# A change to a kernel

A Trainium2 kernel in raw Bass. Each change is traced through the code before it is run; then its result is given, and at the end why.

## The inputs

The reference program's inputs, by name, type and shape:

~~~text
x: float32 [3125, 32]
src: int32 [53125]
dst: int32 [53125]
edge_attr_10: float32 [53125, 10]
edge_attr_16: float32 [53125, 16]
edge_attr_3: float32 [53125, 3]
edge_weight: float32 [53125]
edge_weight1: float32 [53125, 1]
L0_gnn_W1m: float32 [80, 64]
L0_gnn_b1m: float32 [64]
L0_gnn_W2m: float32 [64, 32]
L0_gnn_b2m: float32 [32]
L0_gnn_W1u: float32 [64, 64]
L0_gnn_b1u: float32 [64]
L0_gnn_W2u: float32 [64, 32]
L0_gnn_b2u: float32 [32]
L1_gnn_Wl: float32 [3, 32, 256]
L1_gnn_bl: float32 [3, 256]
L1_gnn_Wr: float32 [3, 32, 256]
L1_gnn_br: float32 [3, 256]
L1_gnn_att: float32 [3, 8, 32]
L1_gnn_conv_bias: float32 [3, 32]
L1_gnn_bn_gamma: float32 [3, 32]
L1_gnn_bn_beta: float32 [3, 32]
L2_gnn_W1: float32 [10, 16]
L2_gnn_W2: float32 [16, 896]
L3_gnn_W1: float32 [3, 32, 32]
L3_gnn_bias1: float32 [32]
L3_gnn_gamma1: float32 [32]
L3_gnn_beta1: float32 [32]
L3_gnn_W2: float32 [3, 32, 32]
L3_gnn_bias2: float32 [32]
L3_gnn_gamma2: float32 [32]
L3_gnn_beta2: float32 [32]
~~~

## The kernel

This version passes the check below. Parts that the changes do not touch are left out, as marked.

~~~python
import concourse.bass as bass
from concourse import mybir
from concourse.alu_op_type import AluOpType as ALU
from contextlib import ExitStack
import itertools
import numpy as np
F32, I32, BF16, U8, F16 = mybir.dt.float32, mybir.dt.int32, mybir.dt.bfloat16, mybir.dt.uint8, mybir.dt.float16
ACT = mybir.ActivationFunctionType
AX = mybir.AxisListType
N, D, E = 3125, 32, 53125
PN, BN = 125, 25
R, J, W = 16, 1, 128
Q, G = 4, 4
C = -(-E // (R * W))
RW = C * W
EP = R * RW
T = R * J
FW = G * W
H = 8
DS = D + H
# ... lines 21 to 24 left out
EPS = 1e-5
# ... lines 26 to 28 left out
NB = G1 * G2
def went(n, back=0):
    return n + 1 + CREDIT - back
def after(eng, sem, count):
    if count > 0:
        eng.wait_ge(sem, count)
class Mem:
    pass
class Step:
# ... lines 38 to 48 left out
    def sb(self, name, shape, dt=F32):
        return self.stack.enter_context(self.nc.sbuf_tensor(f"{self.name}_{name}", shape, dt))
    def ps(self, name, shape, dt=F32):
        return self.stack.enter_context(self.nc.psum_tensor(f"{self.name}_ps_{name}", shape, dt))
    def sems(self, *names):
        made = {n: self.nc.alloc_semaphore(f"{self.name}_{n}") for n in names}
        self.semaphores += made.values()
        return made
    def block(self):
        return self.stack.enter_context(self.nc.Block())
def allocate(nc, ctx, a):
    m = Mem()
    def sb(name, shape, dt):
        return ctx.enter_context(nc.sbuf_tensor(name, shape, dt))
    m.ident = sb("ident", [128, 128], F32)
    m.keep = sb("keep", [128, G, RW], U8)
    m.src = sb("src_ids", [128, (C + 2) * T], I32)
    m.ew = sb("edge_weight_sb", [128, C * T], F32)
    m.first = sb("first_edge", [128, BN], I32)
    m.last = sb("last_edge", [128, BN], I32)
    m.some = sb("some_edges", [PN, BN], F32)
    m.cross_t = sb("crosses", [R - 1, BN, PN], F32)
    m.range_dst = sb("range_dst", [R, 1], I32)
    m.x = sb("x_nodes", [PN, BN * D], F32)
# ... lines 73 to 79 stand in the diff
    m.wide = nc.dram_tensor("node_wide_table", [N, DS], F32).ap()
    m.sums = nc.dram_tensor("sums_dram", [EP, D], F32).ap()
    m.sums_chunks = m.sums.rearrange("(c p r) f -> c p (r f)", c=C, r=R)
    by_chunk = m.starts[0:EP, :].rearrange("(c p r) f -> c p r f", c=C, r=R)
    m.starts_chunks, m.own_chunks = by_chunk[..., 0:D], by_chunk[..., D:DS]
# ... lines 85 to 91 left out
    return m
def link(eng, sem, count, ins):
# ... lines 94 to 106 stand in the diff
        hi = sb("dst_hi", [128, C * T], F32)
        lo = sb("dst_lo", [128, C * T], F32)
# ... lines 109 to 116 left out
        oh_hi = sb("oh_hi", [128, 2, T, PN], BF16)
        oh_lo = sb("oh_lo", [128, 2, T, BN], BF16)
        zeros = sb("zeros", [128, SR * DS // (128 * ZD)], F32)
# ... lines 120 to 130 left out
        ps_t = st.ps("cross", [R - 1, 2, 4, 128], F32)
        groups = [list(range(b, min(b + 4, BN))) for b in range(0, BN, 4)]
# ... lines 133 to 142 stand in the diff
                after(sp, s["keep_made"], g - 1)
                for q in range(Q):
# ... lines 145 to 147 left out
            sp.wait_ge(s["zero_made"], 1)
            blank = m.starts.rearrange("(p z a) b -> p z (a b)", p=128, z=ZD)
# ... lines 150 to 156 stand in the diff
            pool.memset(m.ident[:, :], 0.0).then_inc(s["prep"], 1)
            pool.memset(upper[:, :], 1.0).then_inc(s["prep"], 1)
# ... lines 159 to 166 left out
            pool.affine_select(out=upper[:, :], in_=upper[:, :], compare_op=ALU.is_gt, fill=0.0, base=0,
                               pattern=[[1, PN]], channel_multiplier=-1).then_inc(s["consts_made"], 1)
# ... lines 169 to 181 stand in the diff
            dve.tensor_copy(node[:, :], node_i[:, :])
            dve.tensor_copy(bound[:, :], bound_i[:, :])
            dve.tensor_copy(m.groups[:, :], groups_i[:, :])
            step(dve.tensor_copy(m.place[:, :], place_i[:, :]))
            step(dve.tensor_scalar(m.place[:, :], m.place[:, :], 1.0 / D, 0.499, ALU.mult, ALU.subtract))
            step(dve.tensor_scalar(m.place[:, :], m.place[:, :], ROUND, None, ALU.add))
            step(dve.tensor_scalar(m.place[:, :], m.place[:, :], ROUND, None, ALU.subtract))
            step(dve.tensor_reduce(m.stack[:, :], m.ident[:, :].rearrange("p (u f) -> p f u", f=D), AX.X, ALU.add))
            step(dve.memset(m.last[:, :], 0))
            step(dve.tensor_copy(dstf[:, :], dst[:, :]))
            step(dve.tensor_scalar(hi[:, :], dstf[:, :], 1.0 / BN, 0.48, ALU.mult, ALU.subtract))
            step(dve.tensor_scalar(hi[:, :], hi[:, :], ROUND, None, ALU.add))
            step(dve.tensor_scalar(hi[:, :], hi[:, :], ROUND, None, ALU.subtract))
# ... lines 195 to 224 left out
            dve.tensor_tensor(cross[:, :, :], cross[:, :, :], cross2[:, :, :], ALU.mult).then_inc(s["crosses_made"], 1)
# ... lines 226 to 238 left out
            for t, bs in enumerate(groups):
                dve.wait_ge(s["crosses_turned"], t + 1)
                dve.tensor_copy(m.cross_t[:, bs[0]:bs[-1] + 1, :], ps_t[:, t % 2, 0:len(bs), 0:PN]).then_inc(s["crosses_copied"], 1)
        @block.tensor
        def _(pe):
# ... lines 244 to 247 left out
            with pe.Fori(0, HALF) as i:
                for k in range(2):
                    pe.wait_ge(s["onehots_made"], went(i * 2 + k))
                    for t in range(T):
# ... lines 252 to 257 left out
            pe.wait_ge(s["crosses_made"], 1)
            for t, bs in enumerate(groups):
                after(pe, s["crosses_copied"], t - 1)
                for x, b in enumerate(bs):
                    last = pe.transpose(ps_t[:, t % 2, x, 0:PN], cross[:, b, :], m.ident[0:PN, 0:PN])
                last.then_inc(s["crosses_turned"], 1)
def links_step(nc, m):
# ... lines 265 to 271 stand in the diff
        ps_t = [st.ps(f"t{v}", [128, len(BLOCKS), W]) for v in range(3)]
        block = st.block()
        @block.vector
        def _(dve):
            n = [0]
            def step(ins):
                link(dve, s["chain"], n, ins)
            def order(to, v):
                for g in range(G):
                    last = dve.tensor_copy(to[:, :].rearrange("p (c q g) -> p c q g", q=Q, g=G)[:, :, :, g],
                                           v.rearrange("p (c g q) -> p c g q", q=Q, g=G)[:, :, g, :])
                last.then_inc(s["ordered"], 1)
# ... lines 284 to 291 left out
            step(dve.tensor_scalar(grp[:, :], grp[:, :], ROUND, None, ALU.subtract))
            order(by_q[1], grp[:, :])
            step(dve.scalar_tensor_tensor(src[:, :], grp[:, :], -float(G2), src[:, :], ALU.mult, ALU.add))
            order(by_q[2], src[:, :])
            for v in range(3):
                dve.wait_ge(s["turned"], v + 1)
                full = C * T // 128
                dve.tensor_copy(turned[v][:, 0:full, :], ps_t[v][:, 0:full, :])
                dve.tensor_copy(turned[v][0:BLOCKS[-1][1], full, :], ps_t[v][0:BLOCKS[-1][1], full, :]).then_inc(s["copied"], 1)
        @block.tensor
        def _(pe):
            for v in range(3):
                pe.wait_ge(s["ordered"], v + 1)
# ... lines 305 to 310 stand in the diff
                rows = to.rearrange("c q (g w) -> (c q g) w", w=W)
                sp.wait_ge(s["copied"], v + 1)
                for b, (first, size) in enumerate(BLOCKS):
                    sp.dma_start(rows[first:first + size, :], turned[v][0:size, b, :]).then_inc(s["stored"], 16)
            sp.wait_ge(s["stored"], 16 * 3 * len(BLOCKS))
def norm_step(nc, m, name):
    with Step(nc, name) as st:
        s = st.sems("chain", "var_ready", "std_ready")
        tmp = st.sb("tmp", [PN, BN * D])
        mean = st.sb("mean", [PN, BN])
        var = st.sb("var", [PN, BN])
        block = st.block()
        @block.vector
        def _(dve):
            n = [0]
            def step(ins):
                link(dve, s["chain"], n, ins)
            x3 = m.x[:, :].rearrange("p (b f) -> p b f", f=D)
            t3 = tmp[:, :].rearrange("p (b f) -> p b f", f=D)
            o3 = m.h[:, :].rearrange("p (b f) -> p b f", f=D)
# ... lines 331 to 335 left out
            dve.tensor_scalar(var[:, :], var[:, :], 1.0 / D, EPS, ALU.mult, ALU.add).then_inc(s["var_ready"], 1)
            dve.wait_ge(s["std_ready"], 1)
# ... lines 338 to 341 left out
        def _(act):
            act.wait_ge(s["var_ready"], 1)
            act.activation(var[:, :], var[:, :], ACT.Sqrt).then_inc(s["std_ready"], 1)
PERIOD = 4
def publish_step(nc, m, name):
    with Step(nc, name) as st:
        s = st.sems("rows_ready", "table_stored", "rows_scattered", "border_rows", "border_stored")
        border = st.sb("border", [R, DS])
        block = st.block()
        @block.vector
        def _(dve):
            dve.tensor_copy(m.h_self[0:PN, :, 0:D], m.h[:, :].rearrange("p (b f) -> p b f", f=D)).then_inc(s["rows_ready"], 1)
        @block.sync
        def _(sp):
            sp.dma_start(m.table.rearrange("(p b) f -> p (b f)", b=BN), m.h[:, :]).then_inc(s["table_stored"], 16)
            sp.wait_ge(s["rows_ready"], 1)
            sp.dma_start(m.wide.rearrange("(p b) f -> p (b f)", b=BN), m.h_self[0:PN, :, :].rearrange("p b f -> p (b f)"))\
              .then_inc(s["table_stored"], 16)
            sp.wait_ge(s["table_stored"], 32)
            sp.wait_ge(s["rows_scattered"], 16 * BN)
            sp.wait_ge(s["border_rows"], 16)
            sp.dma_start(m.starts[0:R, :], border[:, :]).then_inc(s["border_stored"], 16)
            sp.wait_ge(s["border_stored"], 16)
        @block.gpsimd
        def _(pool):
            pool.wait_ge(s["rows_ready"], 1)
            for b in range(BN):
                pool.indirect_dma_start(m.starts, bass.IndirectOffsetOnAxis(ap=m.first[:, b:b + 1], axis=0),
                                        m.h_self[:, b, :], None).then_inc(s["rows_scattered"], 16)
            pool.wait_ge(s["table_stored"], 32)
            pool.indirect_dma_start(border[:, :], None, m.wide,
                                    bass.IndirectOffsetOnAxis(ap=m.range_dst[:, 0:1], axis=0))\
                .then_inc(s["border_rows"], 16)
            pool.wait_ge(s["border_rows"], 16)
def collect_step(nc, m, name, sums, rows, to=None):
    with Step(nc, name) as st:
        s = st.sems("chain", "border_loaded", "border_added", "rows_gathered")
        edge = st.sb("edge", [R - 1, D])
        ps_e = st.ps("edge", [PN, 2, 16, D])
        block = st.block()
        @block.sync
        def _(sp):
            sp.dma_start(edge[:, :], sums[EP - R:EP - 1, 0:D]).then_inc(s["border_loaded"], 16)
        @block.tensor
        def _(pe):
            pe.wait_ge(s["border_loaded"], 16)
            for b in range(BN):
                last = pe.matmul(ps_e[:, b // 16, b % 16, :], m.cross_t[:, b, :], edge[:, :], start=True, stop=True)
            last.then_inc(s["border_added"], 1)
        @block.gpsimd
        def _(pool):
            for b in range(BN):
                pool.indirect_dma_start(rows[:, b, :], None, sums,
                                        bass.IndirectOffsetOnAxis(ap=m.last[:, b:b + 1], axis=0))\
                    .then_inc(s["rows_gathered"], 16)
            pool.wait_ge(s["rows_gathered"], 16 * BN)
        @block.vector
        def _(dve):
            n = [0]
            a3 = m.agg[:, :].rearrange("p (b f) -> p b f", f=D) if to is None else to
            dve.wait_ge(s["rows_gathered"], 16 * BN)
            dve.wait_ge(s["border_added"], 1)
            link(dve, s["chain"], n, dve.tensor_tensor(a3, rows[0:PN, :, 0:D], m.some[:, :].unsqueeze(2).broadcast_to([PN, BN, D]), ALU.mult))
            dve.tensor_tensor(a3[:, 0:16, :], a3[:, 0:16, :], ps_e[:, 0, :, :], ALU.add)
            link(dve, s["chain"], n, dve.tensor_tensor(a3[:, 16:BN, :], a3[:, 16:BN, :], ps_e[:, 1, 0:BN - 16, :], ALU.add))
def scan_groups(dve, m, to, new, before, c):
    for g in range(G):
        last = dve.tensor_tensor_scan(to[:, g, :], m.keep[:, g, c * W:(c + 1) * W], new[:, g, :], before[:, g, W - 1:W],
# ... lines 410 to 413 left out
        eng.sem_inc(s[n], CREDIT)
# ... lines 415 to 422 stand in the diff
        s = st.sems("w_zeroed", "w_loaded", "state_zeroed", *[f"src_rows{k}" for k in range(DEEP)],
# ... lines 424 to 432 stand in the diff
        hid = [sb(f"hid{k}", [128, 2, FW]) for k in range(2)]
# ... lines 434 to 441 left out
        table = sb("table", [PN, 3, NB * D], BF16)
# ... lines 443 to 448 left out
        ps_xs = ps("xs", [128, G, W])
# ... lines 450 to 453 left out
        block = st.block()
# ... lines 455 to 464 stand in the diff
            def load_links(n):
                c, q, k = PERIOD * (n // Q), n % Q, n % 2
                after(sp, s["mask_made"], (n - 1) * G1)
                sp.dma_start(grp[k][:, :], m.grp_n[c, q, :].partition_broadcast(PN)).then_inc(s[f"groups_loaded{k}"], 16)
                after(sp, s["selected"], n - 1)
# ... lines 470 to 476 stand in the diff
                sp.dma_start(w1d[32 * q:32 * q + 32, p, 64 * rr:64 * rr + 64], a.W1m[0:32, :]).then_inc(s["w_loaded"], 16)
                sp.dma_start(w1s[32 * q:32 * q + 32, p, 64 * rr:64 * rr + 64], a.W1m[32:64, :]).then_inc(s["w_loaded"], 16)
                sp.dma_start(w1e[16 * q:16 * q + 16, p, 64 * rr:64 * rr + 64], a.W1m[64:80, :]).then_inc(s["w_loaded"], 16)
                sp.dma_start(w2[64 * rr:64 * rr + 64, p, 32 * q:32 * q + 32], a.W2m).then_inc(s["w_loaded"], 16)
# ... lines 481 to 495 stand in the diff
                sp.wait_ge(s[f"sums_stored{k}"], 16 * HALF)
        @block.gpsimd
        def _(pool):
            pool.memset(w1s[:, :, :], 0.0)
# ... lines 500 to 512 stand in the diff
            for t in range(C + 2):
                if t < C:
                    act.wait_ge(s["src_turned"], t + 1)
                    after(act, s["u_made"], t - 1)
                    act.activation(xs[t % 2][:, :, :], ps_xs[:, :, :], ACT.Copy).then_inc(s["src_copied"], 1)
# ... lines 518 to 534 left out
        def _(pe):
            def pick(n, groups):
                for b in groups:
                    pe.wait_ge(s["mask_made"], n * G1 + b + 1)
                    if b == 0:
                        after(pe, s["selected"], n - 1)
                    for v in range(3):
                        last = pe.matmul(ps_p[n % 2][:, :], table[:, v, b * 128:(b + 1) * 128], mask[n % 2][b][:, :],
                                         start=(b == 0 and v == 0), stop=(b == G1 - 1 and v == 2))
                    if b == G1 - 1:
# ... lines 545 to 561 stand in the diff
                after(pe, s["dst_scanned"], c)
                for g in range(G):
# ... lines 564 to 610 left out
        def _(dve):
            n = [0]
            parts = [table[:, v, 0:BN * D] for v in range(3)]
            def make_masks(i):
                dve.wait_ge(s[f"groups_loaded{i % 2}"], 16 * (i // 2 + 1))
                after(dve, s["picked"], i - 1)
                for b in range(G1):
                    dve.tensor_scalar(mask[i % 2][b][:, :], grp[i % 2][:, :], m.groups[:, b:b + 1], None, ALU.is_equal)\
                       .then_inc(s["mask_made"], 1)
            def select(i):
                q, k = i % Q, i % 2
                dve.wait_ge(s[f"places_loaded{k}"], 16 * (i // 2 + 1))
                if i >= Q:
                    dve.wait_ge(s["src_turned"], PERIOD * (i // Q - 1) + 1)
                dve.wait_ge(s["picked"], i + 1)
                dve.scalar_tensor_tensor(prod[:, q, :], plc[k][:, :], m.place[:, 0:1], ps_p[k][:, :],
                                         ALU.is_equal, ALU.mult).then_inc(s["selected"], 1)
# ... lines 628 to 631 left out
            dve.tensor_tensor(parts[2], rest[:, :], parts[1], ALU.subtract).then_inc(s["table_made"], 1)
# ... lines 633 to 655 left out
def mp_update_step(nc, m):
    a = m.a
    GB = 4
    with Step(nc, "mp_update") as st:
        sb = st.sb
        ps = st.ps
        s = st.sems("w_loaded", "joined", "transposed", "copied", "hidden_made", "hidden_ready", "out_made", "added", "bias_added")
# ... lines 663 to 673 left out
        block = st.block()
        @block.sync
        def _(sp):
            sp.dma_start(w1[:, :], a.W1u).then_inc(s["w_loaded"], 16)
            sp.dma_start(w2[:, :], a.W2u).then_inc(s["w_loaded"], 16)
            sp.dma_start(b1[:, :], a.b1u.unsqueeze(1), allow_slow_non_contiguous=True).then_inc(s["w_loaded"], 16)
            sp.dma_start(b2[:, :], a.b2u.partition_broadcast(PN)).then_inc(s["w_loaded"], 16)
        @block.vector
        def _(dve):
            dve.tensor_copy(both[:, :, 0:D], m.h[:, :].rearrange("p (b f) -> p b f", f=D))
            dve.tensor_copy(both[:, :, D:2 * D], m.agg[:, :].rearrange("p (b f) -> p b f", f=D)).then_inc(s["joined"], 1)
            for g, bs in enumerate(groups):
                dve.wait_ge(s["transposed"], g + 1)
                dve.tensor_copy(bt[:, bs[0]:bs[-1] + 1, :], ps_t[:, g % 2, 0:len(bs), 0:PN]).then_inc(s["copied"], 1)
            dve.wait_ge(s["w_loaded"], 64)
            x3 = m.x[:, :].rearrange("p (b f) -> p b f", f=D)
            dve.tensor_tensor(x3, x3, b2[:, :].unsqueeze(1).broadcast_to([PN, BN, D]), ALU.add).then_inc(s["bias_added"], 1)
# ... lines 691 to 695 left out
        def _(act):
            act.wait_ge(s["w_loaded"], 64)
            for g, bs in enumerate(groups):
                act.wait_ge(s["hidden_made"], g + 1)
                act.activation(hid[:, bs[0]:bs[-1] + 1, :],
                               ps_h[:, g % 2, 0:len(bs) * PN].rearrange("p (b n) -> p b n", n=PN), ACT.Relu,
                               bias=b1[:, 0:1]).then_inc(s["hidden_ready"], 1)
        @block.tensor
        def _(pe):
            pe.wait_ge(s["joined"], 1)
            pe.wait_ge(s["w_loaded"], 64)
            for g, bs in enumerate(groups):
                if g >= 2:
                    pe.wait_ge(s["copied"], g - 1)
# ... lines 710 to 712 left out
                pe.wait_ge(s["copied"], g + 1)
# ... lines 714 to 728 left out
def bn_dve(dve, s, n, b, y, out, gamma, beta):
    y3 = y[:, :].rearrange("p (b f) -> p b f", f=D)
    o3 = out[:, :].rearrange("p (b f) -> p b f", f=D)
# ... lines 732 to 735 left out
        link(dve, s["chain"], n, dve.tensor_reduce(
            b["part"][:, 1, :], b["ps"][:, 1, 0:(BN - BA) * D].rearrange("p (b f) -> p f b", f=D), AX.X, ALU.add))
        link(dve, s["chain"], n, dve.tensor_tensor(to[:, :], b["part"][:, 0, :], b["part"][:, 1, :], ALU.add))
    over_nodes(1, b["mean"])
    link(dve, s["chain"], n, dve.tensor_tensor(y3, y3, b["mean"][:, :].unsqueeze(1).broadcast_to([PN, BN, D]), ALU.subtract))
    link(dve, s["chain"], n, dve.tensor_tensor(b["sq"][:, :], y[:, :], y[:, :], ALU.mult))
    over_nodes(2, b["rstd"])
    dve.tensor_scalar(b["rstd"][:, :], b["rstd"][:, :], EPS, None, ALU.add).then_inc(s["bn_var"], 1)
    dve.wait_ge(s["bn_std"], 1)
    link(dve, s["chain"], n, dve.reciprocal(b["rstd"][:, :], b["rstd"][:, :]))
    link(dve, s["chain"], n, dve.tensor_tensor(b["rstd"][:, :], b["rstd"][:, :], gamma[:, :], ALU.mult))
    link(dve, s["chain"], n, dve.tensor_tensor(y3, y3, b["rstd"][:, :].unsqueeze(1).broadcast_to([PN, BN, D]), ALU.mult))
    link(dve, s["chain"], n, dve.tensor_tensor(o3, y3, beta[:, :].unsqueeze(1).broadcast_to([PN, BN, D]), ALU.add))
# ... lines 749 to 754 left out
def bn_act(act, s, b):
    act.wait_ge(s["bn_var"], 1)
    act.activation(b["rstd"][:, :], b["rstd"][:, :], ACT.Sqrt).then_inc(s["bn_std"], 1)
PERIOD = 4
# ... lines 759 to 769 left out
    g.mean = st.sb("mean", [128, D])
# ... lines 771 to 775 left out
    g.rows = st.sb("rows", [128, BN, DS])
# ... lines 777 to 780 left out
def gat_prepare_step(nc, m, g):
    with Step(nc, "gat_prepare") as st:
        s = st.sems("ids_loaded", "chain", "flags_ready", "flags_small", "head_ready", "head_t_made")
# ... lines 784 to 788 left out
        block = st.block()
        @block.sync
        def _(sp):
            for r in range(R):
                sp.dma_start(run[H * r:H * r + H, :], m.a.dst_ext[r * RW:r * RW + RW + 2].partition_broadcast(H))\
                  .then_inc(s["ids_loaded"], 16)
# ... lines 795 to 797 left out
            def step(ins):
                link(dve, s["chain"], n, ins)
# ... lines 800 to 827 left out
        def _(pe):
            pe.wait_ge(s["head_ready"], 1)
            pe.transpose(ps_h[:, :], g.of_head[:, :], m.ident[:, :]).then_inc(s["head_t_made"], 1)
            pe.wait_ge(s["flags_ready"], 1)
            pe.matmul(ps_f[:, :, :], g.of_head[:, :], flags[:, :, :], start=True, stop=True).then_inc(s["flags_small"], 1)
def gat_scores_step(nc, m, g, layer):
    a = m.a
    DEEP = 3
    gathered = [c for c in range(C) if c % PERIOD]
    PICKS = Q * len(range(0, C, PERIOD))
    LEAD = Q + 1
    with Step(nc, f"gat_scores{layer}") as st:
        sb, ps = st.sb, st.ps
# ... lines 841 to 848 left out
        rows = [sb(f"rows{k}", [128, R, D]) for k in range(DEEP)]
# ... lines 850 to 872 left out
        border = sb("border", [R, DS])
        table = sb("table", [PN, 3, NB * D], BF16)
# ... lines 875 to 880 left out
        ps_xs = ps("xs", [128, G, W])
# ... lines 882 to 884 left out
        block = st.block()
        @block.sync
        def _(sp):
            def load(c):
                k = c % DEEP
                after(sp, s["own_turned"], c - DEEP + 1)
                sp.dma_start(starts[k][:, :, :], m.starts_chunks[c]).then_inc(s[f"starts_loaded{k}"], 16)
                sp.dma_start(begin[k][:, :, :], m.own_chunks[c]).then_inc(s[f"starts_loaded{k}"], 16)
# ... lines 893 to 1010 left out
        def _(pe):
# ... lines 1012 to 1065 left out
            def turn_nodes(v):
                after(pe, s["nodes_copied"], v)
                for j in range(-(-len(blocks[v]) // Q)):
                    size = min(Q, len(blocks[v]) - Q * j) * D
                    first = blocks[v][Q * j] * D
# ... lines 1071 to 1125 left out
        def _(dve):
            n = [0]
            def step(ins):
                link(dve, s["chain"], n, ins)
# ... lines 1130 to 1171 left out
            for half in range(2):
                for q in range(Q):
                    first = q * H + 4 * half
# ... lines 1175 to 1239 left out
        sb, ps = st.sb, st.ps
# ... lines 1241 to 1257 left out
        block = st.block()
        @block.tensor
        def _(pe):
            pe.wait_ge(s["ends_ready"], 1)
            pe.matmul(ps_e[:, :, :], g.of_head[:, :], ends[:, :, :], start=True, stop=True).then_inc(s["ends_small"], 1)
            pe.wait_ge(s["carry_ready"], 1)
            pe.matmul(ps_c[:, :, :], g.of_head_t[:, :], total[:, :, :], start=True, stop=True).then_inc(s["carry_made"], 1)
# ... lines 1265 to 1280 left out
            def step(ins):
                link(dve, s["chain"], n, ins)
# ... lines 1283 to 1331 left out
def gat_messages_step(nc, m, g, layer):
    a = m.a
    DEEP = 3
# ... lines 1335 to 1337 left out
    with Step(nc, f"gat_messages{layer}") as st:
        sb, ps = st.sb, st.ps
# ... lines 1340 to 1354 left out
        NT = 2 * Q
        NP = 2
        NV = NT - NP
        ITEMS = NT + 2
        wide = [sb(f"wide{k}", [128, FW]) for k in range(NP)]
        block = st.block()
# ... lines 1361 to 1381 left out
        def _(sp):
            def load(c):
                k = c % DEEP
                after(sp, s["y_made"], (c - DEEP + 1) * NT)
                sp.dma_start(xs[k][:, :, :].rearrange("p g w -> p (g w)"), g.values[c]).then_inc(s[f"values_loaded{k}"], 16)
# ... lines 1387 to 1416 left out
        def _(pe):
# ... lines 1418 to 1457 left out
            def sums(c):
                pe.wait_ge(s["scanned"], c + 1)
                free_slot(c + 1, NT + 1 if c + 1 < C else 0)
                to = slot(c + 1, NT + 1 if c + 1 < C else 0)
# ... lines 1462 to 1578 left out
        def _(pool):
            for c in range(C):
                for x, t in enumerate((2, 6)):
                    pool.wait_ge(s["spread_copied"], NP * c + x + 1)
                    pool.wait_ge(s["y_copied"], c * NT + t + 1)
                    after(pool, s["heads_added"], 2 * (c - 1) + x + 1)
                    pool.tensor_tensor(wx[t][:, :], wide[x][:, :], y[t][:, :], ALU.mult).then_inc(s["weighted_pool"], 1)
# ... lines 1586 to 1588 left out
        sb = st.sb
# ... lines 1590 to 1604 left out
        block = st.block()
        @block.sync
        def _(sp):
            for to, v in ((bl, a.bl), (cb, a.cb), (gamma, a.bng), (beta, a.bnb)):
                sp.dma_start(to[:, :], v[layer].partition_broadcast(PN)).then_inc(s["w_loaded"], 16)
            for h in range(4):
                sp.dma_start(wl[32 * h:32 * h + 32, :, :], a.Wl[layer].rearrange("d (t h f) -> h d t f", t=2, h=4)[h]).then_inc(s["w_loaded"], 16)
# ... lines 1612 to 1614 left out
            def step(ins):
                link(dve, s["chain"], n, ins)
# ... lines 1617 to 1668 left out
        def _(act):
            act.wait_ge(s["own_shifted"], 1)
            act.activation(alpha[:, :, :], alpha[:, :, :], ACT.Exp).then_inc(s["own_made"], 1)
            for k, bs in enumerate(PARTS):
                act.wait_ge(s["own_turned"], k + 1)
                after(act, s["own_used"], k - 1)
                act.activation(own_t[k % 2][:, 0:len(bs), :, :], ps_t[k % 2][:, 0:len(bs), :, :], ACT.Copy).then_inc(s["own_copied"], 1)
            bn_act(act, s, b)
# ... lines 1677 to 1693 left out
def equi_edges_step(nc, m):
    a = m.a
    DEEP = 3
# ... lines 1697 to 1700 left out
    with Step(nc, "equi_edges") as st:
        sb, ps = st.sb, st.ps
# ... lines 1703 to 1721 left out
        axis = sb("axis", [128, 3])
        one = sb("one", [128, 1])
        rows = [sb(f"rows{k}", [128, R, D]) for k in range(DEEP)]
# ... lines 1725 to 1734 left out
        act_t, normed = sb("acted", [128, FW]), sb("normed", [128, FW])
# ... lines 1736 to 1741 left out
        block = st.block()
# ... lines 1743 to 1757 left out
        def _(sp):
            def load_starts(c):
                k = c % DEEP
                after(sp, s["dst_turned"], c - DEEP + 1)
                sp.dma_start(starts[k][:, :, :], m.starts_chunks[c]).then_inc(s[f"starts_loaded{k}"], 16)
# ... lines 1763 to 1803 left out
        def _(pool):
            pool.memset(w1raw[:, :], 0.0).then_inc(s["w1_zeroed"], 1)
            for k in range(2):
                pool.memset(units[k][:, :, 0:8], 1.0).then_inc(s["ones_made"], 1)
            for c in range(C):
                after(pool, s["src_turned"], c - DEEP + 1)
                for r in range(R):
                    pool.indirect_dma_start(rows[c % DEEP][:, r, :], None, m.table,
                                            bass.IndirectOffsetOnAxis(ap=m.src[:, c * T + r:c * T + r + 1], axis=0))\
                        .then_inc(s[f"src_rows{c % DEEP}"], 16)
# ... lines 1814 to 1863 left out
        def _(pe):
# ... lines 1865 to 1928 left out
            for side in range(2):
                for h in range(2):
                    first, last_path = (0, 4) if h == 0 else (4, 7)
# ... lines 1932 to 1965 left out
        def _(dve):
            n = [0]
            def step(ins):
                link(dve, s["chain"], n, ins)
# ... lines 1970 to 2000 left out
                dve.tensor_tensor(normed[:, :], act_t[:, :], wts[c % DEEP][:, :], ALU.mult).then_inc(s["normed"], 1)
# ... lines 2002 to 2027 left out
            wide = red[:, G_, 8:D].rearrange("p (h i) -> p h i", i=3)
# ... lines 2029 to 2081 left out
        block = st.block()
        @block.vector
        def _(dve):
            dve.tensor_tensor(m.x[:, :], m.x[:, :], m.agg[:, :], ALU.add)
# ... lines 2086 to 2093 left out
def tag_hop_step(nc, m, table, name, x):
    AHEAD = 3
    with Step(nc, name) as st:
        sb, ps = st.sb, st.ps
        s = st.sems("table_stored", "table_made", "part_made", "state_zeroed", "src_rows0", "src_rows1", "rows_weighed",
# ... lines 2099 to 2101 left out
        rows = [sb(f"rows{k}", [128, R, D]) for k in range(2)]
# ... lines 2103 to 2116 left out
        block = st.block()
        @block.sync
        def _(sp):
            sp.dma_start(m.table.rearrange("(p b) f -> p b f", b=BN), x).then_inc(s["table_stored"], 16)
# ... lines 2121 to 2149 left out
        def _(pool):
            pool.wait_ge(s["table_stored"], 16)
            for i in range(PAIRS):
                after(pool, s["rows_weighed"], i - 1)
                for r in range(R):
                    pool.indirect_dma_start(rows[i % 2][:, r, :], None, m.table,
                                            bass.IndirectOffsetOnAxis(ap=m.src[:, 2 * i * T + r:2 * i * T + r + 1], axis=0))\
                        .then_inc(s[f"src_rows{i % 2}"], 16)
        @block.vector
        def _(dve):
# ... lines 2160 to 2165 left out
            dve.tensor_tensor(parts[2], rest3, parts[1], ALU.subtract).then_inc(s["table_made"], 1)
            dve.memset(sc[1][:, :, :], 0.0).then_inc(s["state_zeroed"], 1)
            dve.wait_ge(s["state_zeroed"], 1)
            def make_mask(i, b):
# ... lines 2170 to 2175 left out
                dve.tensor_scalar(mask[b][:, :, :], grp[i % 2][:, :, :], m.groups[:, b:b + 1], None, ALU.is_equal)\
                   .then_inc(s["mask_made"], 1)
            def select(i, q):
# ... lines 2179 to 2181 left out
                dve.wait_ge(s["picked"], i * Q + q + 1)
                dve.scalar_tensor_tensor(prod[q][:, :], plc[i % 2][:, q, :], m.place[:, 0:1], ps_p[:, q, :],
                                         ALU.is_equal, ALU.mult).then_inc(s["selected"], 1)
# ... lines 2185 to 2190 left out
            for i in range(PAIRS + 1):
# ... lines 2192 to 2197 left out
                if i >= 1:
                    k = (i - 1) % 2
                    dve.wait_ge(s[f"src_rows{k}"], 16 * T * ((i - 1) // 2 + 1))
# ... lines 2201 to 2206 left out
                if i >= 1:
                    dve.wait_ge(s["gathered"], i)
# ... lines 2209 to 2223 left out
        def _(pe):
            pe.wait_ge(s["table_made"], 1)
            def pick(i, b):
                pe.wait_ge(s["mask_made"], i * G1 + b + 1)
                for q in range(Q):
# ... lines 2229 to 2233 left out
                    if b == G1 - 1:
                        last.then_inc(s["picked"], 1)
                if b < G1 - 1:
                    last.then_inc(s["mask_used"], 1)
            def reduce(i):
                pe.wait_ge(s["selected"], (i + 1) * Q)
# ... lines 2240 to 2243 left out
            def turn_rows(i):
# ... lines 2245 to 2248 left out
                last.then_inc(s["gathered"], 1)
# ... lines 2250 to 2268 left out
        def _(act):
            for c in range(C):
                act.wait_ge(s["sums_turned"], c + 1)
                after(act, s[f"sums_stored{c % 2}"], 16 * (c // 2))
                act.activation(ob[c % 2][:, :], ps_s[c % 2][:, :, :].rearrange("p g n -> p (g n)"), ACT.Copy).then_inc(s["sums_copied"], 1)
def tag_mix_step(nc, m, name, hops, weights, bias_in, gamma_in, beta_in, last_layer):
    with Step(nc, name) as st:
        sb, ps = st.sb, st.ps
        s = st.sems("w_loaded", "transposed", "copied", "mixed", *bn_sems())
# ... lines 2278 to 2286 left out
        block = st.block()
        @block.sync
        def _(sp):
            sp.dma_start(w[:, :], weights.rearrange("k f o -> (k f) o")).then_inc(s["w_loaded"], 16)
            for to, v in ((bias, bias_in), (gamma, gamma_in), (beta, beta_in)):
                sp.dma_start(to[:, :], v.partition_broadcast(PN)).then_inc(s["w_loaded"], 16)
        @block.tensor
        def _(pe):
            for t, bs in enumerate(groups):
                if t >= 2:
                    pe.wait_ge(s["copied"], t - 1)
                for x, blk in enumerate(bs):
                    last = pe.transpose(ps_t[:, t % 2, x, 0:PN], hops[:, blk, :], m.ident[0:PN, 0:PN])
                last.then_inc(s["transposed"], 1)
            pe.wait_ge(s["w_loaded"], 64)
            pe.wait_ge(s["copied"], len(groups))
            for blk in range(BN):
                last = pe.matmul(ps_o[:, blk // 16, (blk % 16) * D:(blk % 16) * D + D], ht[:, blk, :], w[:, :],
                                 start=True, stop=True)
            last.then_inc(s["mixed"], 1)
            bn_pe(pe, m, s, b, y)
        @block.scalar
        def _(act):
            bn_act(act, s, b)
        @block.vector
        def _(dve):
            n = [0]
            def step(ins):
                link(dve, s["chain"], n, ins)
            for t, bs in enumerate(groups):
                dve.wait_ge(s["transposed"], t + 1)
                dve.tensor_copy(ht[:, bs[0]:bs[-1] + 1, :], ps_t[:, t % 2, 0:len(bs), 0:PN]).then_inc(s["copied"], 1)
# ... lines 2319 to 2332 left out
def tag_layer(nc, m):
    a = m.a
    norm_step(nc, m, "tag_norm")
    with Step(nc, "tag") as st:
        hops = st.sb("hops", [PN, BN, HOPS * D])
        table = st.sb("pick_table", [PN, 3, NB * D], BF16)
# ... lines 2339 to 2344 left out
def tag_start_step(nc, m, hops, table):
    with Step(nc, "tag_start") as st:
        block = st.block()
        @block.vector
        def _(dve):
            dve.tensor_copy(hops[:, :, 0:D], m.h[:, :].rearrange("p (b f) -> p b f", f=D))
            dve.memset(table[:, :, BN * D:], 0.0)
def store_step(nc, m, out):
    with Step(nc, "store") as st:
        s = st.sems("out_stored")
        block = st.block()
        @block.sync
        def _(sp):
            sp.dma_start(out.rearrange("(p b) f -> p (b f)", b=BN), m.x[:, :]).then_inc(s["out_stored"], 16)
            sp.wait_ge(s["out_stored"], 16)
# ... lines 2360 to 2370 stand in the diff
        equi_layer(nc, m)
        tag_layer(nc, m)
        store_step(nc, m, out)
def _edge_major(v, fill):
# ... lines 2375 to 2377 left out
    return np.ascontiguousarray(w.reshape((128, C * T) + v.shape[1:]))
# ... lines 2379 to 2412 left out
~~~

## The check

Each version is built for the chip and then run in the instruction-level simulator with its race detector on. The run must end, and the outputs must be finite and agree with the reference within bounds. A version can fail by a data race, a semaphore race, a deadlock, NaN or inf, wrong values, a read of memory that it has not written, or a refusal by the build. The simulator fills memory that was never written with NaN and refuses most reads of bytes that still belong to an earlier tile.

## Change 1, to the kernel above

~~~diff
--- before.py
+++ after.py
@@ -73,7 +73,8 @@
     m.h = sb("h_nodes", [PN, BN * D], F32)
     m.h_self = sb("h_self_nodes", [128, BN, DS], F32)
     m.agg = sb("agg_nodes", [PN, BN * D], F32)
-    m.rows = sb("last_rows", [128, BN, D], F32)
+    m.rows_wide = sb("last_rows", [128, BN, DS], F32)
+    m.rows = m.rows_wide[:, :, 0:D]
     m.ones = sb("ones_over_n", [PN, PN], F32)
     m.table = nc.dram_tensor("node_table", [N, D], F32).ap()
     m.starts = nc.dram_tensor("starts_dram", [SR, DS], F32).ap()
@@ -94,13 +95,24 @@
     count[0] += 1
     ins.then_inc(sem, 1)
     eng.wait_ge(sem, count[0])
+PRE = 6
+PERIOD_MP = 4
+LAST_PICKED = 20
+gathered_mp = [c for c in range(C) if c % PERIOD_MP or c > LAST_PICKED]
+def gather_rows(pool, m, to, c, sem):
+    for r in range(R):
+        pool.indirect_dma_start(to[:, r, :], None, m.table, bass.IndirectOffsetOnAxis(ap=m.src[:, c * T + r:c * T + r + 1], axis=0))\
+            .then_inc(sem, 16)
 def graph_step(nc, m):
+    EARLY = PRE - 1
     a = m.a
     with Step(nc, "graph") as st:
         sb = st.sb
         s = st.sems("consts_made", "dst_loaded", "small_loaded", "run_loaded0", "run_loaded1", "prep",
                  "onehots_made", "counted", "keep_made", "tot_ready", "base_ready", "zero_made", "zero_stored",
-                 "src_loaded", "crosses_made", "crosses_turned", "crosses_copied", "chain")
+                 "src_loaded", "crosses_made", "crosses_turned", "crosses_copied", "chain", "x_loaded", "var_ready", "std_ready", "h_made", "h_stored", "table_stored", "wide_stored", "pre_rows")
+        normed = sb("normed", [PN, BN * D])
+        mean, var = sb("mean", [PN, BN]), sb("var", [PN, BN])
         run = [sb(f"dst_run{k}", [128, RW + 1], I32) for k in range(2)]
         dst = sb("dst_ids", [128, C * T], I32)
         dstf = sb("dst_f", [128, C * T], F32)
@@ -133,10 +145,10 @@
         block = st.block()
         @block.sync
         def _(sp):
+            sp.dma_start(m.x[:, :], a.x.rearrange("(p b) f -> p (b f)", b=BN)).then_inc(s["x_loaded"], 16)
             sp.dma_start(dst[:, :], a.dst_t).then_inc(s["dst_loaded"], 16)
             sp.dma_start(m.src[:, 0:C * T], a.src_t).then_inc(s["src_loaded"], 16)
             sp.dma_start(m.ew[:, :], a.ew_t).then_inc(s["small_loaded"], 16)
-            sp.dma_start(m.x[:, :], a.x.rearrange("(p b) f -> p (b f)", b=BN)).then_inc(s["small_loaded"], 16)
             sp.dma_start(m.range_dst[:, :], a.dst_ext[1:1 + EP].rearrange("(r e) -> r e", r=R)[:, 0:1],
                          allow_slow_non_contiguous=True).then_inc(s["small_loaded"], 16)
             for g in range(G):
@@ -150,7 +162,7 @@
             for z in range(ZD):
                 sp.dma_start(blank[:, z, :], zeros[:, :]).then_inc(s["zero_stored"], 16)
             sp.wait_ge(s["zero_stored"], 16 * ZD)
-            sp.wait_ge(s["small_loaded"], 48)
+            sp.wait_ge(s["small_loaded"], 32)
             sp.wait_ge(s["src_loaded"], 16)
         @block.gpsimd
         def _(pool):
@@ -169,13 +181,42 @@
             pool.memset(zeros[:, :], 0.0).then_inc(s["zero_made"], 1)
             pool.memset(m.ones[:, :], 1.0 / N)
             pool.memset(m.src[:, C * T:], 0)
+            pool.wait_ge(s["src_loaded"], 16)
+            pool.wait_ge(s["table_stored"], 16)
+            for x in range(EARLY):
+                gather_rows(pool, m, m.pre[:, x, :, :], gathered_mp[x], s["pre_rows"])
+            pool.wait_ge(s["pre_rows"], 16 * R * EARLY)
+        @block.scalar
+        def _(act):
+            act.wait_ge(s["var_ready"], 1)
+            act.activation(var[:, :], var[:, :], ACT.Sqrt).then_inc(s["std_ready"], 1)
+            act.wait_ge(s["h_made"], 1)
+            act.dma_start(m.table.rearrange("(p b) f -> p (b f)", b=BN), m.h[:, :]).then_inc(s["table_stored"], 16)
+            act.wait_ge(s["h_stored"], 1)
+            act.dma_start(m.wide.rearrange("(p b) f -> p (b f)", b=BN), m.h_self[0:PN, :, :].rearrange("p b f -> p (b f)"))\
+               .then_inc(s["wide_stored"], 16)
+            act.wait_ge(s["wide_stored"], 16)
         @block.vector
         def _(dve):
             n = [0]
             def step(ins):
                 link(dve, s["chain"], n, ins)
             dve.sem_inc(s["onehots_made"], CREDIT)
-            dve.memset(m.h_self[:, :, :], 0.0)
+            step(dve.memset(m.h_self[:, :, :], 0.0))
+            x3, n3, o3 = (v[:, :].rearrange("p (b f) -> p b f", f=D) for v in (m.x, normed, m.h))
+            dve.wait_ge(s["x_loaded"], 16)
+            step(dve.tensor_reduce(mean[:, :], x3, AX.X, ALU.add))
+            step(dve.tensor_scalar(mean[:, :], mean[:, :], 1.0 / D, None, ALU.mult))
+            step(dve.tensor_tensor(o3, x3, mean[:, :].unsqueeze(2).broadcast_to([PN, BN, D]), ALU.subtract))
+            step(dve.tensor_tensor(n3, o3, o3, ALU.mult))
+            step(dve.tensor_reduce(var[:, :], n3, AX.X, ALU.add))
+            dve.tensor_scalar(var[:, :], var[:, :], 1.0 / D, EPS, ALU.mult, ALU.add).then_inc(s["var_ready"], 1)
+            dve.wait_ge(s["std_ready"], 1)
+            step(dve.reciprocal(var[:, :], var[:, :]))
+            step(dve.tensor_tensor(n3, o3, var[:, :].unsqueeze(2).broadcast_to([PN, BN, D]), ALU.mult))
+            dve.tensor_scalar(m.h[:, :], normed[:, :], 0.0, None, ALU.max).then_inc(s["h_made"], 1)
+            dve.wait_ge(s["h_made"], 1)
+            dve.tensor_copy(m.h_self[0:PN, :, 0:D], o3).then_inc(s["h_stored"], 1)
             dve.wait_ge(s["dst_loaded"], 16)
             dve.wait_ge(s["consts_made"], 1)
             dve.tensor_copy(iota[:, :], iota_i[:, :])
@@ -265,7 +306,7 @@
     BLOCKS = [(b, min(128, C * T - b)) for b in range(0, C * T, 128)]
     with Step(nc, "links") as st:
         sb = st.sb
-        s = st.sems("chain", "ordered", "turned", "copied", "stored")
+        s = st.sems("chain", "ordered", "turned", "copied", "stored", "pre_rows")
         src, hi, grp = sb("src", [128, C * T]), sb("hi", [128, C * T]), sb("grp", [128, C * T])
         by_q = [sb(f"by_q{v}", [128, C * T]) for v in range(3)]
         turned = [sb(f"turned{v}", [128, len(BLOCKS), W], dt) for v, dt in enumerate((F32, F16, BF16))]
@@ -305,6 +346,10 @@
                 for b, (first, size) in enumerate(BLOCKS):
                     last = pe.transpose(ps_t[v][0:size, b, :], by_q[v][:, first:first + size], m.ident[:, :])
                 last.then_inc(s["turned"], 1)
+        @block.gpsimd
+        def _(pool):
+            gather_rows(pool, m, m.pre[:, PRE - 1, :, :], gathered_mp[PRE - 1], s["pre_rows"])
+            pool.wait_ge(s["pre_rows"], 16 * R)
         @block.sync
         def _(sp):
             for v, to in enumerate((m.ew_n, m.grp_n, m.plc_n)):
@@ -415,8 +460,8 @@
 def mp_edges_step(nc, m):
     a = m.a
     DEEP = 3
-    gathered = [c for c in range(C) if c % PERIOD]
-    PICKS = Q * len(range(0, C, PERIOD))
+    gathered = gathered_mp
+    PICKS = Q * len(range(0, LAST_PICKED + 1, PERIOD))
     LEAD = Q
     with Step(nc, "mp_edges") as st:
         sb, ps = st.sb, st.ps
@@ -424,9 +469,11 @@
                     *[f"starts_loaded{k}" for k in range(DEEP)], *[f"ef_loaded{k}" for k in range(DEEP)],
                     "src_turned", "dst_turned", "src_copied", "dst_scanned", "u_made", "hidden_ready", "msg_made", "msg_ready",
                     "msg_scanned", "sums_turned", "sums_copied", "sums_stored0", "sums_stored1", "part_made", "table_made",
-                    "groups_loaded0", "groups_loaded1", "places_loaded0", "places_loaded1", "mask_made", "picked", "selected")
+                    "groups_loaded0", "groups_loaded1", "places_loaded0", "places_loaded1", "mask_made", "picked", "selected",
+                    "rows_scattered", "border_rows", "border_stored")
         rows = [sb(f"rows{k}", [128, R, D]) for k in range(DEEP)]
         starts = [sb(f"starts{k}", [128, R, D]) for k in range(DEEP)]
+        border = sb("border", [R, DS])
         ef = [sb(f"ef{k}", [Q * 16, G, W]) for k in range(DEEP)]
         xs = [sb(f"xs{k}", [128, G, W]) for k in range(2)]
         xd = [sb(f"xd{k}", [128, G, W]) for k in range(2)]
@@ -455,10 +502,12 @@
         n_w = 4 * Q + 2 + Q
         @block.sync
         def _(sp):
-            def load(c):
+            def load_starts(c):
                 k = c % DEEP
                 after(sp, s["dst_turned"], c - DEEP + 1)
                 sp.dma_start(starts[k][:, :, :], m.starts_chunks[c]).then_inc(s[f"starts_loaded{k}"], 16)
+            def load_ef(c):
+                k = c % DEEP
                 after(sp, s["u_made"], c - DEEP + 1)
                 for g in range(G):
                     sp.dma_start(ef[k][:, g, :], a.ef_t[Q * 16 * g:Q * 16 * (g + 1), c * W:(c + 1) * W]).then_inc(s[f"ef_loaded{k}"], 16)
@@ -470,7 +519,7 @@
                 sp.dma_start(plc[k][:, :], m.plc_n[c, q, :].partition_broadcast(128)).then_inc(s[f"places_loaded{k}"], 16)
             for n in range(2):
                 load_links(n)
-            load(0)
+            load_ef(0)
             sp.wait_ge(s["w_zeroed"], 1)
             for q in range(Q):
                 p, rr = q // 2, q % 2
@@ -481,15 +530,24 @@
                 sp.dma_start(b2[32 * q:32 * q + 32, :], a.b2m.unsqueeze(1), allow_slow_non_contiguous=True).then_inc(s["w_loaded"], 16)
             for rr in range(2):
                 sp.dma_start(b1[64 * rr:64 * rr + 64, :], a.b1m.unsqueeze(1), allow_slow_non_contiguous=True).then_inc(s["w_loaded"], 16)
-            load(1)
-            load(2)
-            for n in range(2, LEAD + 4):
+            load_ef(1)
+            load_ef(2)
+            for n in range(2, LEAD + 1):
+                load_links(n)
+            sp.wait_ge(s["rows_scattered"], 16 * BN)
+            sp.wait_ge(s["border_rows"], 16)
+            sp.dma_start(m.starts[0:R, :], border[:, :]).then_inc(s["border_stored"], 16)
+            sp.wait_ge(s["border_stored"], 16)
+            for c in range(DEEP):
+                load_starts(c)
+            for n in range(LEAD + 1, LEAD + 4):
                 load_links(n)
             for c in range(C):
                 sp.wait_ge(s["sums_copied"], c + 1)
                 sp.dma_start(m.sums_chunks[c], ob[c % 2][:, :]).then_inc(s[f"sums_stored{c % 2}"], 16)
                 if c + DEEP < C:
-                    load(c + DEEP)
+                    load_starts(c + DEEP)
+                    load_ef(c + DEEP)
                 if c + LEAD + 4 < PICKS:
                     load_links(c + LEAD + 4)
             for k in range(2):
@@ -500,13 +558,16 @@
             pool.memset(w1d[:, :, :], 0.0)
             pool.memset(w1e[:, :, :], 0.0)
             pool.memset(w2[:, :, :], 0.0).then_inc(s["w_zeroed"], 1)
-            for x, c in enumerate(gathered):
+            for b in range(BN):
+                pool.indirect_dma_start(m.starts, bass.IndirectOffsetOnAxis(ap=m.first[:, b:b + 1], axis=0),
+                                        m.h_self[:, b, :], None).then_inc(s["rows_scattered"], 16)
+                if b == BN - 3:
+                    pool.indirect_dma_start(border[:, :], None, m.wide, bass.IndirectOffsetOnAxis(ap=m.range_dst[:, 0:1], axis=0))\
+                        .then_inc(s["border_rows"], 16)
+            for x, c in enumerate(gathered[PRE:]):
                 if x >= DEEP:
-                    pool.wait_ge(s["src_turned"], gathered[x - DEEP] + 1)
-                for r in range(R):
-                    pool.indirect_dma_start(rows[x % DEEP][:, r, :], None, m.table,
-                                            bass.IndirectOffsetOnAxis(ap=m.src[:, c * T + r:c * T + r + 1], axis=0))\
-                        .then_inc(s[f"src_rows{x % DEEP}"], 16)
+                    pool.wait_ge(s["src_turned"], gathered[PRE + x - DEEP] + 1)
+                gather_rows(pool, m, rows[x % DEEP], c, s[f"src_rows{x % DEEP}"])
         @block.scalar
         def _(act):
             act.wait_ge(s["w_loaded"], 16 * n_w)
@@ -545,17 +606,19 @@
                         last.then_inc(s["picked"], 1)
             def take_in(c):
                 k = c % DEEP
-                if c % PERIOD == 0:
+                if c not in gathered:
                     pe.wait_ge(s["selected"], Q * (c // PERIOD + 1))
                     after(pe, s["src_copied"], c)
                     for q in range(Q):
                         last = pe.matmul(ps_xs[32 * q:32 * q + 32, :, :], m.stack[:, :], prod[:, q, :], start=True, stop=True)
                 else:
-                    x = gathered.index(c)
-                    pe.wait_ge(s[f"src_rows{x % DEEP}"], 16 * T * (x // DEEP + 1))
+                    x = gathered.index(c) - PRE
+                    held = m.pre[:, PRE + x, :, :] if x < 0 else rows[x % DEEP]
+                    if x >= 0:
+                        pe.wait_ge(s[f"src_rows{x % DEEP}"], 16 * T * (x // DEEP + 1))
                     after(pe, s["src_copied"], c)
                     for g in range(G):
-                        last = pe.transpose(ps_xs[:, g, :], rows[x % DEEP][:, g * Q:(g + 1) * Q, :].rearrange("p q f -> p (q f)"),
+                        last = pe.transpose(ps_xs[:, g, :], held[:, g * Q:(g + 1) * Q, :].rearrange("p q f -> p (q f)"),
                                             m.ident[:, :])
                 last.then_inc(s["src_turned"], 1)
                 pe.wait_ge(s[f"starts_loaded{k}"], 16 * (c // DEEP + 1))
@@ -2360,11 +2423,11 @@
 def program(nc, a, out):
     with ExitStack() as ctx:
         m = allocate(nc, ctx, a)
-        graph_step(nc, m)
-        links_step(nc, m)
-        norm_step(nc, m, "mp_norm")
-        publish_step(nc, m, "mp_publish")
-        mp_edges_step(nc, m)
+        with Step(nc, "early") as st:
+            m.pre = st.sb("rows", [128, PRE, R, D])
+            graph_step(nc, m)
+            links_step(nc, m)
+            mp_edges_step(nc, m)
         collect_step(nc, m, "mp_collect", m.sums, m.rows)
         mp_update_step(nc, m)
         gat_layers(nc, m)
~~~

### Trace

1. Hunks in order.
   - `allocate`: `m.rows` becomes the view `m.rows_wide[:, :, 0:D]`, row 40 floats instead of 32.
   - New globals `PRE = 6`, `PERIOD_MP = 4`, `LAST_PICKED = 20`, `gathered_mp`, and the helper `gather_rows`.
   - `graph_step`: eight semaphores; `normed`, `mean`, `var`; `m.x` load moved first under `x_loaded`; `small_loaded` 48 becomes 32; pool gathers into `m.pre`; a scalar block; the norm on vector.
   - `links_step`: a gpsimd block gathers `m.pre` slot 5.
   - `mp_edges_step`: `gathered`, `PICKS`, `border`, three semaphores, `load` split in two, scatter and border copy moved in, `take_in` reads `m.pre`.
   - `program`: `norm_step` and `publish_step` dropped for this layer; outer Step "early" holds `m.pre`.

2. Does the view `m.rows` still fit its reader? `collect_step` writes `rows[:, b, :]`, [128, 32], from `sums` [EP, 32], and reads `rows[0:PN, :, 0:D]`. Partitions stay in dim 0 and the last run is 32 contiguous floats. Columns 32..39 of `m.rows_wide` are not read through this view. Growth is 25·8·4 = 800 bytes.

3. The chunk lists. C = ceil(53125/2048) = 26. `gathered_mp` is 1,2,3,5,6,7,9,10,11,13,14,15,17,18,19,21,22,23,24,25, twenty entries. Picked chunks are 0,4,8,12,16,20, six of them, and `PICKS = Q * len(range(0, 21, 4))` = 24. The two lists partition 0..25. Chunk 24 has moved from picking to gathering, and `if c not in gathered` sends it to the transpose branch.

4. The norm on vector. `x_loaded` reaches 16 from one DMA and vector waits for 16. Each dependent operation through `var` is wrapped in `step`. The `var` write increments `var_ready`; scalar waits for 1, applies Sqrt in place and increments `std_ready`; vector waits for that before `reciprocal`. `n3 = o3 * var` is linked, so `tensor_scalar(m.h, normed, ...)` overwrites `m.h` after its last reader. `dve.wait_ge(s["h_made"], 1)` precedes the copy into `m.h_self`, and the memset is now linked too. The Trainium skill warns that VectorE's drain does not make a same-engine read-after-write safe; each such pair here has its wait.
   The result is the ReLU of the normalised rows. Lines 338 to 341 of `norm_step` are left out, so the old formula cannot be compared line by line; its printed `var` line has the same 1/D and EPS.

5. Does the table exist before gathers read it? Scalar waits `h_made`, then stores `m.h` to `m.table` with 16 on `table_stored`. Pool waits `src_loaded` 16 and `table_stored` 16 before `gather_rows`. The Trainium skill states that DMAs through one engine are unordered and that a full increment means the data has landed, which this relies on. `m.wide` is stored after `h_stored`, and scalar waits `wide_stored` 16 before its block ends. The first `m.wide` read is two steps later.

6. Could these engines block each other in `graph_step`? Vector waits for the first sync DMA and for scalar. Scalar waits for vector only. Pool's new waits come after its printed increments `consts_made` and `zero_made`. Its last wait is 16·16·5 = 1280, matching five calls of sixteen DMAs. Sync waits on neither scalar nor the new pool part. The path is acyclic. `small_loaded` now receives `m.ew` and `m.range_dst`, 32 in all; no other wait on it is printed, and any in left-out lines cannot be judged.

7. `m.pre` bytes. Slots 0..4 hold chunks 1,2,3,5,6; slot 5, written in `links_step`, holds `gathered_mp[5]` = 7 and is waited for at 16·16 = 256. In `take_in`, c = 1 gives x = -6 and slot 0; c = 7 gives x = -1 and slot 5. Every slot is written and its completion awaited in an earlier step. The Step "early" outlives all three steps.

8. Remaining gathers. Pool runs `gathered[PRE:]`, fourteen entries. c = 9 gives x = 0, and tensor waits `src_rows0` at 256. Pool at x = 3 (c = 13) waits `src_turned` for `gathered[6] + 1` = 10, the turn of chunk 9, which freed slot 0. c = 24 gives x = 12, slot 0, wait 256·5 = 1280, the fifth fill (x = 0,3,6,9,12). c = 25 gives x = 13, slot 1, also the fifth fill. Each count agrees.

9. Is the scatter ordered against readers of `m.starts`? Pool issues 25 scatters, 400 in all, and after b = 22 a gather from `m.wide` into `border`. Sync waits `rows_scattered` 400 and `border_rows` 16, stores `m.starts[0:R]`, waits 16, and only then issues `load_starts(0..2)`. Later loads follow on the same sequencer. Zeros were awaited in `graph_step` by `zero_stored`. The gather reads `m.wide`, so its position among scatters is harmless. `m.h_self` has 128 written partitions because of the memset.

10. Does the sync queue lock up? Before the scatter wait it does `load_links(0..4)`. `load_links(4)` needs `mask_made` 3·G1 and `selected` 3. Chunk 0's `take_in` asks for `selected` 4 before it asks for `starts_loaded0`, and selects 0..3 have no `src_turned` wait since i < Q. So selects 0..2 precede the first printed need of starts. Pool's scatters need nothing from tensor; its `w_zeroed` comes first, so the weight loads finish. After starts 0..2, `load_links(5..7)` runs; n = 7 needs `selected` 6, and the three starts and three `ef` chunks it may depend on are already issued. In the loop, c = 0 loads starts 3, waiting `dst_turned` 1, then `ef` 3, waiting `u_made` 1, the order of the old `load`. The last link load is c = 15, n = 23. The tensor and vector main loops are partly left out.

11. `select(20)` waits `src_turned` PERIOD·4 + 1 = 17, the turn of chunk 16, before reusing `prod`. `take_in(20)` waits `selected` 24, which equals `PICKS`. No printed wait asks for a 25th pick.

12. New operands and space. Scalar's DMAs go between SBUF and DRAM. No new pool operand lies in PSUM. The transposes read `held` as [128, 128] from SBUF, as from `rows`. `m.pre` is 6·16·32·4 = 12288 bytes per partition, and `graph_step` adds 3200 + 200; the whole total cannot be formed from the printed lines.

13. Weighing. No printed count disagrees and no new read lacks an awaited write. The remaining doubt is space, plus left-out loops that could still test `c % PERIOD`. The riskiest new access is `load_starts` reading rows scattered in the same step; `sp.wait_ge(s["rows_scattered"], 16 * BN)` together with the `border_stored` wait closes it. The forecast is a pass.

Verdict before the run: it passes the check (chance of passing: 82 in 100).

### Result

The version passed the check. It also gave the right result on a Trainium2 chip.

## Why change 1 passed

A near version failed with a semaphore race:

~~~text
SemaphoreRace: Pool (I-106) waits for semaphore $123 graph_table_stored >= 16, which can be met by Activation (I-351) (incremented it to 16) and also by Activation (I-353) (incremented it to 32): on hardware the wait may pass after either.
~~~

From that version to this one:

~~~diff
--- before.py
+++ after.py
@@ -111,5 +111,5 @@
         s = st.sems("consts_made", "dst_loaded", "small_loaded", "run_loaded0", "run_loaded1", "prep",
                  "onehots_made", "counted", "keep_made", "tot_ready", "base_ready", "zero_made", "zero_stored",
-                 "src_loaded", "crosses_made", "crosses_turned", "crosses_copied", "chain", "x_loaded", "var_ready", "std_ready", "h_made", "h_stored", "table_stored", "pre_rows")
+                 "src_loaded", "crosses_made", "crosses_turned", "crosses_copied", "chain", "x_loaded", "var_ready", "std_ready", "h_made", "h_stored", "table_stored", "wide_stored", "pre_rows")
         normed = sb("normed", [PN, BN * D])
         mean, var = sb("mean", [PN, BN]), sb("var", [PN, BN])
@@ -195,6 +195,6 @@
             act.wait_ge(s["h_stored"], 1)
             act.dma_start(m.wide.rearrange("(p b) f -> p (b f)", b=BN), m.h_self[0:PN, :, :].rearrange("p b f -> p (b f)"))\
-               .then_inc(s["table_stored"], 16)
-            act.wait_ge(s["table_stored"], 32)
+               .then_inc(s["wide_stored"], 16)
+            act.wait_ge(s["wide_stored"], 16)
         @block.vector
         def _(dve):
~~~

The easiest place to break is Pool's `pool.wait_ge(s["table_stored"], 16)`, the line that holds the first `gather_rows` back until `m.table` is stored. Scalar issues two stores in a row: `m.h` to `m.table`, then, after `act.wait_ge(s["h_stored"], 1)`, `m.h_self` to `m.wide`. That wait concerns vector's copy; it does not wait for the first store to land.

In the near version both stores incremented `table_stored`. The message names Pool (I-106) waiting for 16, which Activation (I-351) or Activation (I-353) could meet; these are likely the `m.table` and `m.wide` stores in that order. The message shows the rule: a wait may not be one that an increment it did not count can also meet, unless that increment is ordered after the wait or after the increments that the wait counted; the second store here is ordered after neither. The Trainium skill's DMA page gives the mechanism: up to 16 SDMA engines add their parts independently, and two DMAs in flight on one semaphore can fill the count before the first has landed. Pool could then gather stale rows.

Here the second store ends in `.then_inc(s["wide_stored"], 16)` and scalar waits `act.wait_ge(s["wide_stored"], 16)`. In `graph_step` only the `m.table` store raises `table_stored`, so 16 means that store is complete. The simulator run and the chip run both agree.

The trace in hindsight. The forecast was right. Step 5 decided it: it lists 16 on `table_stored` for one store and `wide_stored` for the other, and ties 16 to landed data. It never asks what would happen if the two stores shared a semaphore, and step 13 ranks another access as the riskiest, so the real risk is closed by fact but not named.

Step 6 is false in "Scalar waits for vector only": scalar also waits for its own DMA, `act.wait_ge(s["wide_stored"], 16)`. The conclusion that the path is acyclic stands.

Steps 4, 6, 10, 12 and 13 left points open on unprinted lines. The pass settles the doubts about the norm formula, space, and leftover waits and loops, for the checked input.

To carry over. When a change issues a second DMA while an earlier one may be in flight, and another engine waits for the earlier one alone, check that the two increment different semaphores.
